# A change to a kernel

A Trainium2 kernel in raw Bass for eight cores. Each change is traced through the code before it is run; then its result is given, and at the end why.

## The inputs

From the reference program:

~~~python
kernel_name = 'mk_early_fusion_embed_d2_tok_img1024_r4_cbd2b0'
~~~

The reference program's inputs, by name, type and shape, before any split over the cores:

~~~text
x: float32 [4, 3, 224, 224]
x_txt: int32 [4, 512]
mask_BS_i1_0: int32 [4, 512]
L0_tok_weight: float32 [256, 768]
L0_tok_class_token: float32 [1, 1, 256]
L0_tok_pos_embedding: float32 [1, 1, 256]
L0_txt_emb: float32 [28, 256]
L0_txt_pca_lookup: float32 [28, 20]
L0_txt_proj_w: float32 [20, 256]
L0_txt_proj_b: float32 [256]
L0_txt_fus_w: float32 [512, 256]
L0_txt_fus_b: float32 [256]
L0_txt_ln_g: float32 [256]
L0_txt_ln_b: float32 [256]
L0_attn_Wqkv: float32 [256, 768]
L0_attn_Wproj: float32 [256, 256]
L0_attn_lambda_q1: float32 [128]
L0_attn_lambda_k1: float32 [128]
L0_attn_lambda_q2: float32 [128]
L0_attn_lambda_k2: float32 [128]
L0_ffn_w_gate: float32 [1024, 256]
L0_ffn_w_up: float32 [1024, 256]
L0_ffn_w_down: float32 [256, 1024]
L1_attn_Wq: float32 [16, 256, 64]
L1_attn_bq: float32 [16, 64]
L1_attn_Wk: float32 [16, 256, 64]
L1_attn_bk: float32 [16, 64]
L1_attn_Wv: float32 [16, 256, 64]
L1_attn_bv: float32 [16, 64]
L1_attn_Wc: float32 [1024, 256]
L1_attn_bc: float32 [256]
L1_ffn_norm1_w: float32 [256]
L1_ffn_w1: float32 [1024, 256]
L1_ffn_act_scale: float32 [1]
L1_ffn_act_bias: float32 [1]
L1_ffn_norm2_w: float32 [1024]
L1_ffn_w2: float32 [256, 1024]
~~~

## The kernel

This version passes the check below. Parts that the changes do not touch are left out, as marked.

~~~python
from contextlib import ExitStack
import concourse.bass as bass
from concourse import mybir
F32 = mybir.dt.float32
BF16 = mybir.dt.bfloat16
F32R = mybir.dt.float32r
I32 = mybir.dt.int32
ALU = mybir.AluOpType
ACT = mybir.ActivationFunctionType
AX = mybir.AxisListType
P = 128
NCORES = 8
# ... lines 13 to 21 left out
NT = -(-T // P)
TP = NT * P
TAIL = T - (NT - 1) * P
TILES = NT
D = 256
DC = D // P
FF = 1024
FC = FF // P
MAGIC = 12582912.0
# ... lines 31 to 37 left out
class Kernel:
    def __init__(self, nc, args, out, ctx):
        self.nc, self.a, self.out, self.ctx = nc, args, out, ctx
        self.stage = "all_"
        self.sems = []
        self.stored = self.sem(ctx, "output_stored")
# ... lines 44 to 47 left out
        self.identf = self.sb(ctx, "identf", [P, P], F32)
# ... lines 49 to 61 left out
        self.qs = dram("q_scratch", [TP, 512])
        self.kvs = dram("kv_scratch", [2, TP, 128])
# ... lines 64 to 68 left out
    def sem(self, ctx, name):
        made = ctx.enter_context(self.nc.semaphore(self.stage + name))
        self.sems.append(made.num)
        return made
    def place_attn1(self):
        ctx, self.stage = self.ctx, "all_"
# ... lines 75 to 79 left out
        self.late = [self.wv[:, :, :, :].rearrange("p c h d -> p (c h d)"), self.wc[:, :, :].rearrange("p m n -> p (m n)")]
# ... lines 81 to 84 left out
        ctx, self.stage = self.ctx, "all_"
# ... lines 86 to 89 left out
    def weight_parts(self, eng, m, s_upper, before, s_rest):
        both = ((self.wq, self.wq_parts), (self.wk, self.wk_parts))
        for w, parts in both:
            upper_part(eng, parts[0][:, m % 2, :, :, :], w[:, :, 2 * m:2 * m + 2, :]).then_inc(s_upper, 1)
        eng.wait_ge(s_upper, before + 2)
        for w, parts in both:
            rest_part(eng, parts[1][:, m % 2, :, :, :], w[:, :, 2 * m:2 * m + 2, :], parts[0][:, m % 2, :, :, :]).then_inc(s_rest, 1)
# ... lines 97 to 122 left out
    def load_late(self, sp):
        for n, i in enumerate(LATE):
            w = self.a[WEIGHTS[i]]
            sp.dma_start(self.late[n].rearrange("p (c n) -> p c n", n=w.shape[1]), w.rearrange("(c p) n -> p c n", p=P)).then_inc(self.s_late[n], 16)
# ... lines 127 to 134 left out
    def clear_semaphores(self):
        low, high = min(self.sems), max(self.sems) + 1
        assert len(set(self.sems)) == high - low
        with self.nc.Block() as block:
            @block.gpsimd
            def _(pool):
                pool.sem_clear(range(low, high))
WEIGHTS = ["L0_tok_weight", "L0_ffn_w_gate", "L0_ffn_w_up", "L0_ffn_w_down", "L1_ffn_w1", "L1_ffn_w2"]
# ... lines 143 to 146 left out
TEXT_AT = 1 + NPATCH
PATCH_ROWS = [(0, 0, 1 + HALF, 0, 1), (1, 96, P, 0, 1 + HALF), (1, 0, TEXT_AT - P, 1, 1 + HALF - P)]
XQ_LEAD = 1 + HALF - P // 2
class RawHeads:
    def __init__(self, k, ctx):
        k.stage = "raw_"
        self.raw = k.sb(ctx, "raw", [P, GROUPS, NT, 6, HD], F32)
        self.lam = k.sb(ctx, "lam", [P, 4, 128], F32)
        self.s_raw = [k.sem(ctx, f"loaded{g}") for g in range(GROUPS)]
        self.s_lam = k.sem(ctx, "lam_loaded")
        self.s_stored = k.sem(ctx, "projections_stored")
        self.stack = k.sb(ctx, "stack", [P, 2, NT, 5, ST], BF16)
        self.rest = k.sb(ctx, "rest", [P, 2, NT, 5, HD], F32)
        self.zero = k.sb(ctx, "zero", [P, 1], F32)
        self.mask = k.sb(ctx, "mask", [P, BANK_COLS], BF16)
        self.s_mask = k.sem(ctx, "masks")
        self.s_init, self.s_step, self.s_split = k.sem(ctx, "constants"), k.sem(ctx, "split_step"), k.sem(ctx, "split")
        self.rows = [m.rearrange("t (c d) -> (t c) d", d=HD) for m in (k.qs, k.kvs[0], k.kvs[1])]
    def load_rows(self, sp, g, n, rows, at):
        sp.dma_start(self.raw[:, g, :, n, :], rows[at:at + TP, :].rearrange("(c p) d -> p c d", p=P)).then_inc(self.s_raw[g], 16)
    def load_scores(self, sp, g):
        q_rows, k_rows, _ = self.rows
        for r in range(QH):
            self.load_rows(sp, g, r, q_rows, g * QH * T + r * T)
# ... lines 171 to 173 left out
    def constants(self, pool):
        causal_mask(pool, self.mask, self.s_mask)
        pool.memset(self.zero[:, :], 0.0).then_inc(self.s_init, 1)
        pool.memset(self.stack[:, :, :, 4, 96:98], 1.0).then_inc(self.s_init, 1)
# ... lines 178 to 184 stand in the diff
        part = lambda r, i: self.stack[:, s, :, r, i * HD:(i + 1) * HD]
        q, kk, both = slice(0, 4), slice(4, 5), slice(0, 5)
        if half != 1:
            eng.tensor_tensor(part(both, 0), x, zeros(5), ALU.add).then_inc(step, 1)
            eng.wait_ge(step, n + 1)
            eng.tensor_tensor(t1, x, part(both, 0), ALU.subtract).then_inc(step, 1)
            eng.wait_ge(step, n + 2)
            eng.tensor_tensor(part(both, 3), t1, zeros(5), ALU.add).then_inc(step, 1)
            eng.wait_ge(step, n + 3)
            eng.tensor_tensor(t2, t1, part(both, 3), ALU.subtract).then_inc(step, 1)
        if half == 0:
            return
        eng.wait_ge(step, n + 4)
        eng.tensor_tensor(part(q, 1), part(q, 0), zeros(4), ALU.add)
        eng.tensor_copy(part(q, 4), part(q, 0))
        eng.tensor_copy(part(q, 2), part(q, 3))
        eng.tensor_copy(part(q, 5), t2[:, :, q, :])
# ... lines 202 to 204 left out
        eng.tensor_copy(part(kk, 4), t2[:, :, kk, :]).then_inc(self.s_split, 1)
def tiles_read(g):
    return min(TILES, -(-(T * (g + 1) + TP - T) * HD // 128 // P))
class Front:
    def __init__(self, k, heads, ctx):
        k.stage = "front_"
        rows = [k.a[n].shape[0] // P for n in WEIGHTS[:W1]]
        cols = [k.a[n].shape[1] for n in WEIGHTS[:W1]]
        self.rows, self.cols = rows, cols
        self.x = k.sb(ctx, "x", [P, HALF * PATCH], F32)
        self.w = [k.sb(ctx, f"w{i}", [P, rows[i], cols[i]], F32) for i in range(W1)]
        self.tern = [k.sb(ctx, f"tern{i}", [P, rows[i], cols[i] + (P // 2 - PX_BLOCK if i == TOK else 0)], BF16) for i in range(W1)]
# ... lines 217 to 244 left out
        dve.wait_ge(self.s_rs, n + 1)
    def normed(self, k, dve, t):
# ... lines 247 to 252 stand in the diff
        queue.dma_start(front.w[i][:, :, :], k.a[WEIGHTS[i]].rearrange("(c p) n -> p c n", p=P)).then_inc(front.s_w[i], 16)
def stage_embed(k, front):
# ... lines 255 to 257 left out
    x, w, tern = front.x, front.w, front.tern
    with ExitStack() as ctx:
        sb = lambda n, s, t=F32: k.sb(ctx, n, s, t)
        ps = lambda n, s, t=F32: k.ps(ctx, n, s, t)
        sem = lambda n: k.sem(ctx, n)
# ... lines 263 to 316 left out
        with nc.Block() as block:
# ... lines 318 to 336 left out
            def _(pool):
                pool.memset(k.ident[:, :], 0.0).then_inc(s_zero, 1)
                pool.memset(k.identf[:, :], 0.0).then_inc(s_zero, 1)
                pool.wait_ge(s_zero, 2)
                for m in (k.ident, k.identf):
                    pool.affine_select(out=m[:, :], in_=m[:, :], compare_op=ALU.not_equal, fill=1.0,
                                       base=0, pattern=[[-1, P]], channel_multiplier=1).then_inc(s_id, 1)
                pool.memset(front.magic[:, :], MAGIC).then_inc(s_magic, 1)
# ... lines 345 to 350 left out
                pool.memset(tern[TOK][:, :, FEAT:], 0.0).then_inc(s_tpad, 1)
                pool.memset(moh[:, 0:1], 0.0).then_inc(s_tx, 1)
                pool.memset(moh[:, TXT + 1:TXT + 2], 0.0).then_inc(s_tx, 1)
                pool.iota(io_i[:, :], pattern=[[0, 1]], base=0, channel_multiplier=1).then_inc(s_tx, 1)
# ... lines 355 to 364 left out
                pool.tensor_tensor(mk[:, :], moh[:, 0:TXT], moh[:, 1:TXT + 1], ALU.add).then_inc(s_tx, 1)
                pool.wait_ge(s_tx, 9)
                pool.tensor_tensor(one_pass(win[:, LEAD:LEAD + TXT]), mk[:, :], moh[:, 2:TXT + 2], ALU.add).then_inc(s_win, 1)
                pool.wait_ge(s_pz, 1)
                for n, (_, _, _, _, off) in enumerate(PATCH_ROWS):
                    pool.affine_select(out=place[:, n, :], in_=place[:, n, :], compare_op=ALU.not_equal, fill=1.0,
                                       base=off, pattern=[[-1, P]], channel_multiplier=1).then_inc(s_place, 1)
# ... lines 372 to 433 left out
            def _(dve):
# ... lines 435 to 496 left out
                def text_rows(n, t0, t1):
# ... lines 498 to 503 left out
                    for t in range(t0, t1):
                        dve.wait_ge(s_nrm, t + 1)
                        at = TEXT_AT // P + t
# ... lines 507 to 527 left out
                for n, (_, r0, r1, tile, _) in reversed(list(enumerate(PATCH_ROWS))):
                    if n == 0:
                        dve.wait_ge(s_eo, len(PATCH_ROWS) - 1)
                    dve.scalar_tensor_tensor(out=k.h[r0:r1, tile, :], in0=ps_patch[n][r0:r1, :], scalar=dqh[r0:r1, n:n + 1],
                                             in1=(pos if n else pos0)[r0:r1, :], op0=ALU.mult, op1=ALU.add).then_inc(s_eo, 1)
            @block.tensor
            def _(pe):
# ... lines 535 to 539 left out
                pe.transpose(ps_tab[0:20, 128:128 + VOC], pca[:, :], k.identf[0:VOC, 0:VOC]).then_inc(s_trt, 1)
# ... lines 541 to 590 left out
                def patch_part(n, px):
                    half, r0, r1, _, off = PATCH_ROWS[n]
                    at = 0 if n != 1 else P // 2
# ... lines 594 to 615 left out
def weight_unit(dve, k, front, which, ps_sum, s_tot, s_unit):
    lo, hi = which[0], which[-1] + 1
    dve.wait_ge(s_tot, 1)
    for i in which:
        dve.tensor_scalar(k.unit[:, i:i + 1], ps_sum[:, i:i + 1], 1.0 / (front.rows[i] * P * front.cols[i]), QEPS,
# ... lines 621 to 634 left out
def norm_recip(dve, tiles, sd, rstd, s_sd, s_rs):
    dve.wait_ge(s_sd, 1)
# ... lines 637 to 643 stand in the diff
HD = 16
LAST = T - 512
# ... lines 646 to 650 left out
Q_END = [min(at + rows, T) for at, rows in zip(Q_AT, Q_ROWS)]
A_TILES = [[(5, 0, 512, 0)], [(4, 0, Q_AT[4], 0)], [(3, 0, Q_END[3], 0)], [(2, 0, Q_END[2], 0), (4, Q_AT[4], P, Q_END[2])],
# ... lines 653 to 655 left out
AU = len(A_TILES)
B_TILES = [[(0, 0, 512, 0)], [(1, 128, 384, 0), (3, 384, 128, 384)], [(2, 256, 256, 0), (0, 512, LAST, 256)],
           [(1, 512, LAST, 0), (2, 512, LAST, LAST), (5, 640, TAIL, 2 * LAST)], [(3, 512, LAST, 0), (4, 512, LAST, LAST)]]
B_COLS = [sum(x[2] for x in t) for t in B_TILES]
B_AT = [sum(B_COLS[:n]) for n in range(len(B_TILES))]
PT_COLS = sum(B_COLS)
PIECES = sorted(((j, q, n, B_AT[u] + c) for u, t in enumerate(B_TILES) for j, q, n, c in t), key=lambda x: (x[1] >= 512, x[0]))
DIAGONAL = [n for n, (j, q, _, _) in enumerate(PIECES) if q == j * P]
# ... lines 664 to 669 stand in the diff
    pool.wait_ge(s, 1)
    pool.affine_select(out=mask[:, MASK_AT:], in_=mask[:, MASK_AT:], compare_op=ALU.is_ge, fill=NEG, base=0,
                       pattern=[[-1, P]], channel_multiplier=1).then_inc(s, 1)
# ... lines 673 to 677 left out
def stage_qkv(k, front):
    nc, a = k.nc, k.a
    k.stage = "qkv_"
    w, tern, heads = front.w, front.tern, front.heads
    with ExitStack() as ctx:
        sb = lambda n, s, t=F32: k.sb(ctx, n, s, t)
        sem = lambda n: k.sem(ctx, n)
# ... lines 685 to 692 left out
        s_tr, s_xT, s_mm, s_oq, s_okv = sem("turned"), sem("xT_ready"), sem("projected"), sem("q_out"), sem("kv_out")
        s_stored = heads.s_stored
# ... lines 695 to 697 left out
        jobs = wide_jobs(GATE, k.gateT) + wide_jobs(UP, k.upT) + tall_jobs(DOWN, k.downT)
        jobs_after = lambda t: [n for n in (2 * t - 2, 2 * t - 1) if 0 <= n < len(jobs)]
        with nc.Block() as block:
            @block.sync
            def _(sp):
                for i, t in enumerate(TILE_ORDER):
                    sp.wait_ge(s_oq, i + 1)
                    sp.wait_ge(s_okv, i + 1)
# ... lines 706 to 716 stand in the diff
                heads.constants(pool)
                heads.split(pool, 0, heads.s_step, 1)
            @block.vector
            def _(dve):
# ... lines 721 to 725 left out
                for i, t in enumerate(TILE_ORDER):
# ... lines 727 to 734 left out
                    if i < len(order):
                        dve.wait_ge(s_mag, i + 1)
                        dve.tensor_scalar(w[order[i]][:, :, :], w[order[i]][:, :, :], -MAGIC, 1.0, ALU.add, ALU.min).then_inc(s_min, 1)
                        dve.wait_ge(s_min, i + 1)
                        dve.tensor_scalar(tern[order[i]][:, :, :], w[order[i]][:, :, :], -1.0, None, ALU.max).then_inc(s_tern, 1)
                    for n in jobs_after(i)[1:2]:
                        dve.wait_ge(s_wt, n + 1)
                        dve.tensor_copy(jobs[n][2], ps_w[:, n % 2, :]).then_inc(s_wev[1], 1)
# ... lines 743 to 746 left out
            def _(act):
                def x_out(t):
# ... lines 749 to 751 left out
                    act.activation(xT[:, t % 2, :], ps_x[:, t % 2, 0:D], ACT.Copy).then_inc(s_xT, 1)
# ... lines 753 to 756 left out
                def weights_out(n):
                    act.wait_ge(s_wt, n + 1)
                    act.activation(jobs[n][2], ps_w[:, n % 2, :], ACT.Copy).then_inc(s_wev[0], 1)
# ... lines 760 to 762 left out
                for i, t in enumerate(TILE_ORDER):
# ... lines 764 to 768 left out
                    act.activation(o[:, t, 0:512], ps_q[:, i % 2, :], ACT.Copy).then_inc(s_oq, 1)
# ... lines 770 to 774 left out
            def _(pe):
# ... lines 776 to 797 left out
                def turn_weights(n):
                    i, blocks, _ = jobs[n]
                    pe.wait_ge(s_tern, order.index(i) + 1)
# ... lines 801 to 815 left out
def stage_heads(k, front):
    nc, a = k.nc, k.a
    k.stage = "heads_"
    with ExitStack() as ctx:
        sb = lambda n, s, t=F32: k.sb(ctx, n, s, t)
        sem = lambda n: k.sem(ctx, n)
# ... lines 822 to 824 left out
        qT = sb("qT", [ST, QH, TP], BF16)
# ... lines 826 to 829 left out
        e = sb("e", [P, 2, QH, PT_COLS])
        oT = sb("oT", [P, TP])
        rc, w = sb("rc", [P, 2, NT, QH]), sb("w", [P, 2, NT, QH, HD])
        lam = front.lam
        lt = sb("lt", [P, 8])
        coef = sb("coef", [P, QH])
        zero, s_split = front.zero, front.s_split
        mask = front.mask
        psA = k.ps(ctx, "psA", [P, 3, 512], F32)
        psB = k.ps(ctx, "psB", [P, 2, 512], F32)
# ... lines 840 to 852 stand in the diff
            @block.sync
# ... lines 854 to 860 stand in the diff
                k.load_late(sp)
            @block.gpsimd
            def _(pool):
# ... lines 864 to 866 left out
                pool.memset(k.late_magic[:, :], MAGIC)
                def add_pairs(g, s):
                    for half, (c0, c1) in enumerate(((0, 4), (4, 6))):
                        pool.wait_ge(s_on, 2 * g + half + 1)
                        x = w[:, s, c0:c1, :, :].rearrange("p c (n two) d -> p c n two d", two=2)
                        pool.tensor_tensor(k.att[:, c0:c1, g * 32:(g + 1) * 32].rearrange("p c (n d) -> p c n d", n=2),
                                           x[:, :, :, 0, :], x[:, :, :, 1, :], ALU.add).then_inc(s_att, 1)
                front.split(pool, 1, front.s_step)
                pool.wait_ge(s_init, 2)
# ... lines 876 to 891 stand in the diff
                        front.split(pool, g + 2, front.s_step)
                    if g >= 2:
                        add_pairs(g - 2, s)
                for g in range(NG + 2):
                    period(g)
            @block.scalar
            def _(act):
                def q_out(n, r):
                    act.wait_ge(s_Q, n + 1)
                    act.activation(qT[0:96, r, :], psQ[0:96, 0:TP], ACT.Copy).then_inc(s_qT, 1)
                def m_out(n, r):
                    act.wait_ge(s_M, n + 1)
                    act.activation(qT[96:98, r, 0:T + 1], psMb[96:98, 0:T + 1], ACT.Copy).then_inc(s_mT, 1)
                for n in range(3):
                    q_out(n, n)
                m_out(0, 0)
# ... lines 908 to 914 stand in the diff
                            act.wait_ge(s_lt, 2)
                            act.activation(lt[:, 2:4], lt[:, 0:2], ACT.Exp).then_inc(s_le, 1)
                        for u in range(5):
                            act.wait_ge(s_B, 5 * n + u + 1)
                            act.activation(e[:, s, r, B_AT[u]:B_AT[u] + B_COLS[u]], psB[:, (r + u) % 2, 0:B_COLS[u]], ACT.Exp,
                                           scale=HD ** -0.5).then_inc(s_exp, 1)
                            if u == 1 and (n + 3 < 4 * NG):
                                q_out(n + 3, (r + 3) % 4)
                            if u == M_STEP - 1 and (n + 1 < 4 * NG):
                                m_out(n + 1, (r + 1) % 4)
                act.wait_ge(front.s_stored, 32 * TILES)
                for g in range(NG):
                    period(g)
                for n, unread in enumerate((k.w1T, k.w2T)):
                    act.wait_ge(k.s_late[n], 16)
                    act.activation(unread[:, :, :].rearrange("p a b -> p (a b)"), k.late[n], ACT.Abs, accum_out=k.late_sum[:, n:n + 1]).then_inc(s_lsum, 1)
            @block.vector
            def _(dve):
                dve.memset(negm[:, :, :], 0.0).then_inc(s_initv, 1)
                dve.memset(oT[:, T:TP], 1.0).then_inc(s_initv, 1)
                dve.wait_ge(s_initv, 2)
                def lambda_sums():
                    dve.wait_ge(front.s_lam, 64)
                    lv = lam[:, :, :].rearrange("p (m two) n -> p m two n", two=2)
                    dve.tensor_tensor(lv[:, :, 0, :], lv[:, :, 0, :], lv[:, :, 1, :], ALU.mult).then_inc(s_lt, 1)
                    dve.wait_ge(s_lt, 1)
                    dve.tensor_reduce(lt[:, 0:2], lv[:, :, 0, :], AX.X, ALU.add).then_inc(s_lt, 1)
                def lambda_factors():
                    dve.wait_ge(s_le, 1)
                    dve.tensor_tensor(lt[:, 4:5], lt[:, 2:3], lt[:, 3:4], ALU.subtract).then_inc(s_lt, 1)
                    dve.memset(coef[:, :], 1.0 - LAMBDA_INIT).then_inc(s_lt, 1)
                    dve.wait_ge(s_lt, 4)
                    dve.tensor_scalar(lt[:, 5:6], lt[:, 4:5], LAMBDA_INIT, -(1.0 - LAMBDA_INIT), ALU.add, ALU.mult).then_inc(s_lt, 1)
                    dve.wait_ge(s_lt, 5)
# ... lines 949 to 951 left out
                def maxima(n, s, between):
                    if n == 0:
                        dve.wait_ge(front.s_mask, 2)
                    for u, tile in enumerate(A_TILES):
                        dve.wait_ge(s_A, AU * n + u + 1)
                        for i, k0, cols, at in tile:
# ... lines 958 to 961 left out
                            else:
                                end = MASK_AT + Q_END[i] - Q_AT[i]
                                if k0:
                                    dve.wait_ge(s_max, AU * n + FAR_UNIT[i] + 1)
                                last = dve.tensor_tensor_reduce(masked[0:rows, M_AT[i]:M_AT[i] + cols], scores, mask[0:rows, end - cols:end], -1.0, far if k0 else 3e38,
                                                                ALU.add, ALU.min, negm[0:rows, s, i:i + 1])
                        last.then_inc(s_max, 1)
                        between(u)
                def negate(n, s, u):
                    if u == 0:
                        dve.wait_ge(s_max, AU * n + AU)
                        if n >= 2:
                            dve.wait_ge(s_M, n - 1)
                        dve.tensor_copy(mS[:, s, :, 0], negm[:, s, :]).then_inc(s_mh, 1)
                    if u == 1:
# ... lines 977 to 984 stand in the diff
                    dve.wait_ge(s_K, g + 1)
# ... lines 986 to 992 stand in the diff
                        dve.tensor_tensor(rc[:, 1, c0:c1, :], rc[:, 0, c0:c1, :],
                                          coef[:, :].unsqueeze(1).to_broadcast([P, c1 - c0, QH]), ALU.mult).then_inc(s_rc2, 1)
                        dve.wait_ge(s_rc2, 2 * g + half + 1)
                        dve.wait_ge(s_att, 2 * g + 2)
                        dve.tensor_tensor(w[:, s, c0:c1, :, :], o[:, :, :, 0:HD],
                                          rc[:, 1, c0:c1, :].unsqueeze(3).to_broadcast([P, c1 - c0, QH, HD]), ALU.mult).then_inc(s_on, 1)
# ... lines 999 to 1001 left out
                def period(g):
                    s = g % 2
                    for r in range(QH):
                        n = 4 * g + r
                        def between(u):
                            if n + 1 < 4 * NG:
                                negate(n + 1, (r + 1) % 2, u)
                            if r == 0 and u in (2, 4) and (g >= 2):
                                o_copy(g - 2, u // 2 - 1)
                        if n + 2 < 4 * NG:
                            maxima(n + 2, r % 2, between)
                        elif n + 1 < 4 * NG or r == 0:
                            for u in range(5):
                                between(u)
                        if r in (1, 2) and (g >= 2):
                            o_out(g - 2, s, r - 1)
                        if r == 0 and (g + 1 < NG):
                            k_out(g + 1, 1 - s)
                        if n == 1:
# ... lines 1021 to 1028 stand in the diff
                    dve.tensor_scalar(k.unit[:, i:i + 1], psB[:, 0, n:n + 1], 1.0 / (rows * cols), QEPS, ALU.mult, ALU.max).then_inc(s_lunit, 1)
                dve.wait_ge(s_lunit, 2)
                dve.reciprocal(k.late_scale[:, :], k.unit[:, W1:W2 + 1])
            @block.tensor
            def _(pe):
# ... lines 1034 to 1046 left out
                        last = pe.transpose(psMb[96:98, Q_AT[c]:Q_AT[c] + rows], mS[0:rows, s, c, :], k.ident[0:rows, 0:rows])
                    last.then_inc(s_M, 1)
# ... lines 1049 to 1055 stand in the diff
                        pe.wait_ge(s_qT, n + 1)
                    bank = (AU * n + u) % 3
                    if AU * n + u >= 3:
                        pe.wait_ge(s_max, AU * n + u - 2)
                    for i, k0, cols, at in A_TILES[u]:
                        rows = Q_ROWS[i]
                        last = pe.matmul(psA[0:rows, bank, at:at + cols], qT[0:96, r, Q_AT[i]:Q_AT[i] + rows], kT[0:96, s, k0:k0 + cols],
                                         start=True, stop=True)
                    last.then_inc(s_A, 1)
                def scores_b(n, r, s, u):
                    if u == 0:
                        pe.wait_ge(s_mT, n + 1)
                    if 5 * n + u >= 2:
                        pe.wait_ge(s_exp, 5 * n + u - 1)
                    for j, q0, cols, at in B_TILES[u]:
                        last = pe.matmul(psB[:, (r + u) % 2, at:at + cols], kT[:, s, j * P:(j + 1) * P], qT[:, r, q0:q0 + cols],
                                         start=True, stop=True)
                    last.then_inc(s_B, 1)
                def pv(g, s, piece):
                    j, q0, cols, at = PIECES[piece]
                    if piece == 0:
                        pe.wait_ge(s_vc, g + 1)
                        pe.wait_ge(s_exp, 20 * g + 20)
# ... lines 1079 to 1091 stand in the diff
                pe.wait_ge(s_initv, 2)
                pe.wait_ge(s_kT, 1)
                turn_q(0, 0)
                for n in range(2):
                    for u in range(AU):
# ... lines 1097 to 1100 left out
                def period(g):
                    s = g % 2
                    has_b, has_pv, has_o = g < NG, 1 <= g <= NG, g >= 2
                    for r in range(QH):
                        n = 4 * g + r
                        has_a, has_m, has_q = n + 2 < 4 * NG, n + 1 < 4 * NG, n + 3 < 4 * NG
# ... lines 1107 to 1109 left out
                        for u in range(1, 6):
# ... lines 1111 to 1114 left out
                            if u == 2 and has_m and has_o and r in (2, 3):
                                pe.wait_ge(s_on, 2 * (g - 2) + r - 1)
# ... lines 1117 to 1123 left out
                            if has_pv and 0 <= u - PV_STEP < PIECES_AT[r + 1] - PIECES_AT[r]:
                                pv(g - 1, 1 - s, PIECES_AT[r] + u - PV_STEP)
                        if r == 0 and (g + 1 < NG):
                            pe.wait_ge(s_qT, n + 4)
                            pe.wait_ge(s_mT, n + 2)
                            turn_k(g + 1, 1 - s)
                        if r in (1, 2) and has_o:
                            if has_q:
                                pe.wait_ge(s_qT, n + 4)
                            if has_m:
                                pe.wait_ge(s_mT, n + 2)
                            elif r == 2 or g > NG:
# ... lines 1136 to 1143 stand in the diff
Z_EARLY = P * T // D // P
Z_BANK = [t % 3 for t in range(TILES)]
LATE_BEHIND = (3, 5)
def stage_proj(k):
    nc, a = k.nc, k.a
    k.stage = "proj_"
    with ExitStack() as ctx:
        sb = lambda n, s, t=F32: k.sb(ctx, n, s, t)
        sem = lambda n: k.sem(ctx, n)
        wp = k.wp
        aT, yT = sb("aT", [P, DC, TP]), sb("yT", [P, DC, T])
        z, zT = sb("z", [P, TILES, D]), sb("zT", [P, TILES, D])
        st6 = sb("st6", [P, TILES, 6])
        psT = k.ps(ctx, "psT", [P, 4, 512], F32)
        psY = k.ps(ctx, "psY", [P, 4, 512], F32)
        tern = sb("tern", [P, 2, 2048], BF16)
        jobs = wide_jobs(0, k.w1T) + tall_jobs(1, k.w2T)
        psW = [psT[:, bank, :].bitcast(BF16) for bank in (3, 2, 3, 3)]
        s_lmag, s_lmin, s_ltern, s_lt, s_lev = sem("late_rounded"), sem("late_clipped_above"), sem("late_tern_ready"), sem("late_turned"), sem("late_out")
        s_tail = sem("tail_zeroed")
        s_T, s_aT, s_Y, s_yT = sem("turned"), [sem(f"aT_ready{c}") for c in range(DC)], sem("projected"), [sem(f"yT_ready{c}") for c in range(DC)]
        s_st = [sem(f"y_stored{c}") for c in range(DC)]
        s_z = [sem(f"z_loaded{i}") for i in range(TILES)]
# ... lines 1167 to 1170 left out
        with nc.Block() as block:
            @block.sync
            def _(sp):
                flat = k.ys[0:T, :].rearrange("t n -> (t n)").rearrange("(c p t) -> p c t", c=DC, p=P)
# ... lines 1175 to 1180 stand in the diff
                            continue
                        rows = min(P, T - t * P)
# ... lines 1183 to 1185 left out
            @block.gpsimd
            def _(pool):
# ... lines 1188 to 1198 stand in the diff
                    dve.wait_ge(s_iota, 1)
                    dve.tensor_copy(row_f[:, :], row_i[:, :]).then_inc(s_rowf, 1)
                    dve.wait_ge(s_rowf, 1)
                    dve.tensor_scalar(k.perm[:, :, :], k.slot_row[:, :, :], row_f[:, 0:1], None, ALU.is_equal).then_inc(s_perm, 1)
                    for n in range(2):
                        dve.tensor_scalar(k.later[:, n, :], k.slot_row[:, n, :], k.slot_col[:, n:n + 1], NEG, ALU.is_lt, ALU.mult).then_inc(s_later, 1)
                    dve.memset(k.sel[:, :], 0.0).then_inc(s_later, 1)
                    dve.wait_ge(s_later, 3)
                    dve.wait_ge(s_perm, 1)
                    dve.tensor_copy(k.sel[:, 0:OWN_TAIL], k.perm[:, 1, 0:OWN_TAIL]).then_inc(s_perm, 1)
# ... lines 1209 to 1221 stand in the diff
                    dve.wait_ge(s_h, t + 1)
                    dve.bn_stats(st6[:, t, :], k.h[:, t, :]).then_inc(s_bn, 1)
                    dve.wait_ge(s_bn, t + 1)
                    dve.bn_aggr(k.mv[:, t, :], st6[:, t, :]).then_inc(s_mv, 1)
            @block.scalar
            def _(act):
                act.wait_ge(s_T, 1)
                act.activation(aT[:, 0, :].rearrange("p (two n) -> p two n", two=2), psT[:, 0:2, 0:TP // 2], ACT.Copy).then_inc(s_aT[0], 1)
                def round_up(n):
                    act.activation(k.late[n], k.late[n], ACT.Identity, bias=k.late_magic[:, 0:1], scale=k.late_scale[:, n:n + 1]).then_inc(s_lmag, 1)
                round_up(0)
                for c in range(DC):
# ... lines 1234 to 1239 stand in the diff
                    if t in LATE_BEHIND:
                        n = 2 + LATE_BEHIND.index(t)
                        act.wait_ge(s_lt, n + 1)
                        act.activation(jobs[n][2], psW[n], ACT.Copy).then_inc(s_lev, 1)
                act.wait_ge(s_mv, TILES)
                act.activation(k.sd[:, :], k.mv[:, :, 1], ACT.Sqrt, bias=k.epsc[:, 0:1]).then_inc(s_sd, 1)
            @block.tensor
            def _(pe):
                half = NT // 2
                for c in range(DC):
                    for t in range(NT):
                        last = pe.transpose(psT[:, 2 * c + t // half, t % half * P:(t % half + 1) * P], k.att[:, t, c * P:(c + 1) * P], k.identf[:, :])
# ... lines 1252 to 1261 left out
                def turn_late(n):
                    pe.wait_ge(s_ltern, jobs[n][0] + 1)
# ... lines 1264 to 1266 left out
                    last.then_inc(s_lt, 1)
                def turn(t):
                    pe.wait_ge(s_z[t], 16)
                    if t == 2:
                        pe.wait_ge(s_lev, 2)
# ... lines 1272 to 1286 left out
                for t in range(TILES):
# ... lines 1288 to 1290 left out
                    if t + 1 in LATE_BEHIND:
                        n = 2 + LATE_BEHIND.index(t + 1)
                        pe.wait_ge(s_lev, n)
                        turn_late(n)
def stage_ffn(k, second):
# ... lines 1296 to 1298 left out
    with ExitStack() as ctx:
        sb = lambda n, s, t=F32: k.sb(ctx, n, s, t)
        sem = lambda n: k.sem(ctx, n)
# ... lines 1302 to 1333 left out
        s_r2, s_out = sem("rstd_squared"), k.stored
# ... lines 1335 to 1337 left out
        with nc.Block() as block:
# ... lines 1339 to 1348 left out
            def _(dve):
# ... lines 1350 to 1400 left out
                def hidden(t, s):
                    for half in range(2):
                        cols = slice(512 * half, 512 * half + 512)
# ... lines 1404 to 1416 left out
                def units(t, s, between):
# ... lines 1418 to 1421 left out
                    if second:
                        dve.wait_ge(s_rt, t + 1)
                        dve.reciprocal(c(5), c(4)).then_inc(s_am, 1)
                        factor, base = c(5), 2 * t + 2
                    else:
                        factor, base = cB[:, tt], t + 1
# ... lines 1428 to 1441 left out
                def last_hidden():
# ... lines 1443 to 1445 left out
                    for half in range(2):
                        cols = slice(512 * half, 512 * half + 512)
# ... lines 1448 to 1650 left out
BANK = 512
# ... lines 1652 to 1655 left out
    if it in (0, PAIRS - 1):
        return FIRST_ORDER if it == 0 else LAST_ORDER
    return [what for what in ORDER if what != "v" or it < PAIRS - 2]
S_BANK = [(0, 2), (0, 2), (0, 1), (2, 3), (0, 1), (2, 3)]
# ... lines 1660 to 1674 left out
def stage_attn1(k, heads):
    nc, a = k.nc, k.a
    k.stage = "attn1_"
    with ExitStack() as ctx:
        sb = lambda n, s, t=F32: k.sb(ctx, n, s, t)
        sem = lambda n: k.sem(ctx, n)
# ... lines 1681 to 1708 left out
        s_S, s_max, s_exp, s_rcp, s_vp = sem("scores"), sem("maxima"), sem("exps"), sem("recips"), sem("vp_ready")
        s_pv, s_hT, s_W, s_h = sem("pv"), sem("hT_ready"), sem("out_projected"), sem("h_added")
# ... lines 1711 to 1725 left out
        with nc.Block() as block:
# ... lines 1727 to 1811 left out
            def _(dve):
# ... lines 1813 to 1816 left out
                for t in range(TILES):
                    cols = slice(t * P, (t + 1) * P)
# ... lines 1819 to 1889 left out
            def _(pe):
# ... lines 1891 to 1905 left out
                def scores(it, s, j):
# ... lines 1907 to 1915 left out
                    at = [BANK * S_BANK[j][hh] + scores_at(j) for hh in range(2)]
# ... lines 1917 to 1962 left out
                def pv(it, s, j):
                    if j == 0:
                        pe.wait_ge(s_vp, it)
                        if it >= 2:
                            pe.wait_ge(s_hT, it - 1)
                    rows = K_ROWS[j]
                    for hh in range(2):
                        last = pe.matmul(psO[DK * hh:DK * hh + DK, OWN * j:OWN_T], vp[0:rows, hh, j, :], e[0:rows, s, hh, E_AT[j]:E_AT[j] + Q_OWN[j]],
                                         start=(j == 0), stop=(j == NT - 1))
                    if j == NT - 1:
                        last.then_inc(s_pv, 1)
# ... lines 1974 to 2030 left out
    last = [t for t in own if t < TAIL] + [TAIL - 1] * parity + [t for t in other if t < TAIL - parity]
# ... lines 2032 to 2058 left out
        rows = joined[core // 2, parity::2]
        rows[:, :] = r.results[core]["out_0"][0:rows.shape[0]]
    return joined
~~~

## The check

Each version is built for the chip and then run in the instruction-level simulator with its race detector on. The run must end, and the outputs must be finite and agree with the reference within bounds. A version can fail by a data race, a semaphore race, a deadlock, NaN or inf, wrong values, a read of memory that it has not written, or a refusal by the build. The simulator fills memory that was never written with NaN and refuses most reads of bytes that still belong to an earlier tile.

## Change 1, to the kernel above

~~~diff
--- before.py
+++ after.py
@@ -178,7 +178,7 @@
         pool.wait_ge(self.s_init, 2)
     def split(self, eng, g, step, half=None):
         s, n = g % 2, 4 * g
-        eng.wait_ge(self.s_raw[g], 96 if tiles_read(g) > EARLY_TILES else 80)
+        eng.wait_ge(self.s_raw[g], 80 if g in LOAD_BEHIND else 96)
         zeros = lambda n: self.zero[:, :].unsqueeze(2).unsqueeze(3).to_broadcast([P, NT, n, HD])
         x = self.raw[:, g, :, 0:5, :]
         t1, t2 = [self.rest[:, i, :, :, :] for i in range(2)]
@@ -247,6 +247,8 @@
         dve.tensor_scalar(self.xn[:, t, :], k.h[:, t, :], self.mv[:, t, 0:1], self.rstd[:, t:t + 1], ALU.subtract, ALU.mult).then_inc(self.s_xn, 1)
 BATCHES = ((2, 4), (0, 2), (4, 6))
 SPLIT_BEHIND = 3
+LOAD_BEHIND = {0: 1, 1: 3}
+STORED_BEFORE = {0: 2, 1: 3}
 TILE_ORDER = (2, 0, 1, 3, 4, 5)
 def load_ffn_weights(k, front, queue):
     for i in FFN_WEIGHTS:
@@ -637,7 +639,6 @@
     dve.reciprocal(rstd[:, 0:tiles], sd[:, 0:tiles]).then_inc(s_rs, 1)
     dve.wait_ge(s_rs, 1)
 GROUPS = 8
-EARLY_TILES = 1
 ST = 98
 NG = GROUPS
 QH = 4
@@ -664,6 +665,7 @@
 PIECES_AT = [0, 0, 4, 7, 10]
 PV_STEP = 1
 M_STEP = 3
+TURN_BEHIND = 7
 MASK_AT = BANK_COLS - P
 def causal_mask(pool, mask, s):
     pool.memset(mask[:, :], 0.0).then_inc(s, 1)
@@ -706,11 +708,9 @@
                     rows = slice(t * P, (t + 1) * P)
                     sp.dma_start(k.qs[rows, :], o[:, t, 0:512]).then_inc(s_stored, 16)
                     sp.dma_start(k.kvs[:, rows, :].rearrange("two p n -> p two n"), o[:, t, 512:768].rearrange("p (two n) -> p two n", two=2)).then_inc(s_stored, 16)
-                    if t >= EARLY_TILES:
-                        continue
-                    sp.wait_ge(s_stored, 32 * (i + 1))
                     for g in range(GROUPS):
-                        if tiles_read(g) == t + 1:
+                        if LOAD_BEHIND.get(g) == i:
+                            sp.wait_ge(s_stored, 32 * STORED_BEFORE[g])
                             heads.load_scores(sp, g)
             @block.gpsimd
             def _(pool):
@@ -840,13 +840,14 @@
         psO = k.ps(ctx, "psO", [P, 2, 512], F32)
         psM = k.ps(ctx, "psM", [P, 512], F32)
         psQ = psMb = psM[:, :].bitcast(BF16)
+        turned = lambda g, half: {(NG - 2, 1): psA[:, 0, :], (NG - 1, 0): psA[:, 1, :], (NG - 1, 1): psA[:, 2, :]}.get((g, half), psM)
         s_lt, s_le, s_coef = sem("lam_step"), sem("lam_exp"), sem("coef_ready")
         s_init, s_initv = sem("constants_pool"), sem("constants_dve")
         s_vc = sem("v_copied")
         s_K, s_kT, s_Q, s_qT, s_M, s_mT = sem("k_turned"), sem("kT_ready"), sem("q_turned"), sem("qT_ready"), sem("m_turned"), sem("mT_ready")
         s_A, s_max, s_mh, s_mS = sem("scoresA"), sem("maxed"), sem("m_high"), sem("mS_ready")
         s_B, s_exp, s_pv, s_oT, s_oturn, s_on = sem("scoresB"), sem("exps"), sem("pv"), sem("oT_ready"), sem("o_turned"), sem("o_read")
-        s_sel = sem("diagonal_cut")
+        s_sel, s_sel3 = sem("diagonal_cut"), sem("diagonal_cut_first_heads")
         s_lsum, s_ltot, s_lunit = sem("late_sums"), sem("late_totals"), sem("late_unit_step")
         s_rc1, s_rc2, s_att = sem("recip"), sem("coefs"), sem("att_written")
         with nc.Block() as block:
@@ -854,7 +855,7 @@
             def _(sp):
                 sp.wait_ge(front.s_stored, 32 * TILES)
                 for g in range(GROUPS):
-                    if tiles_read(g) > EARLY_TILES:
+                    if g not in LOAD_BEHIND:
                         front.load_scores(sp, g)
                     front.load_values(sp, g)
                 k.load_attn1(sp)
@@ -876,16 +877,24 @@
                 def period(g):
                     s = g % 2
                     if 1 <= g <= NG:
-                        pool.wait_ge(s_exp, 20 * g)
-                        for piece in DIAGONAL:
-                            _, _, cols, at = PIECES[piece]
-                            block = e[:, 1 - s, :, at:at + min(P, cols)]
-                            pool.affine_select(out=block, in_=block, compare_op=ALU.is_ge, fill=0.0, base=0,
-                                               pattern=[[0, QH], [1, min(P, cols)]], channel_multiplier=-1).then_inc(s_sel, 1)
+                        def cut(r0, r1, signal):
+                            for piece in DIAGONAL:
+                                _, _, cols, at = PIECES[piece]
+                                block = e[:, 1 - s, r0:r1, at:at + min(P, cols)]
+                                pool.affine_select(out=block, in_=block, compare_op=ALU.is_ge, fill=0.0, base=0,
+                                                   pattern=[[0, r1 - r0], [1, min(P, cols)]], channel_multiplier=-1).then_inc(signal, 1)
+                        if g < NG:
+                            pool.wait_ge(s_exp, 20 * g)
+                            cut(0, QH, s_sel)
+                        else:
+                            pool.wait_ge(s_exp, 20 * g - 5)
+                            cut(0, QH - 1, s_sel3)
+                            pool.wait_ge(s_exp, 20 * g)
+                            cut(QH - 1, QH, s_sel)
                     if g < NG:
                         pool.wait_ge(front.s_raw[g], 96)
                         if g >= 2:
-                            pool.wait_ge(s_pv, g - 1)
+                            pool.wait_ge(s_pv, 2 * g - 2)
                         pool.tensor_tensor(v[:, s, :, 0:HD], raw[:, g, :, 5, :], zero[:, :].unsqueeze(2).to_broadcast([P, NT, HD]), ALU.add).then_inc(s_vc, 1)
                     if g + 2 < NG:
                         pool.wait_ge(s_Q, 4 * g + 4)
@@ -908,7 +917,7 @@
                 def period(g):
                     s = g % 2
                     if g >= 2:
-                        act.wait_ge(s_pv, g - 1)
+                        act.wait_ge(s_pv, 2 * g - 2)
                     for r in range(QH):
                         n = 4 * g + r
                         if n == 3:
@@ -977,8 +986,7 @@
                         dve.wait_ge(s_mh, n + 1)
                         dve.tensor_tensor(mS[:, s, :, 1], negm[:, s, :], mS[:, s, :, 0], ALU.subtract).then_inc(s_mS, 1)
                 def o_copy(g, half):
-                    if half == 0:
-                        dve.wait_ge(s_pv, g + 1)
+                    dve.wait_ge(s_pv, 2 * g + half + 1)
                     c0, c1 = ((0, 512), (512, T))[half]
                     dve.tensor_copy(oT[:, c0:c1], psO[:, half, 0:c1 - c0]).then_inc(s_oT, 1)
                 def k_out(g, s):
@@ -986,7 +994,7 @@
                     dve.tensor_copy(kT[:, s, :], psQ[0:ST, 0:TP]).then_inc(s_kT, 1)
                 def o_out(g, s, half):
                     for c0, c1 in (((0, 4), (4, 6))[half],):
-                        o = psM[:, 0:(c1 - c0) * P].rearrange("p (c r d) -> p c r d", r=QH, d=32)
+                        o = turned(g, half)[:, 0:(c1 - c0) * P].rearrange("p (c r d) -> p c r d", r=QH, d=32)
                         dve.wait_ge(s_oturn, 2 * g + half + 1)
                         dve.reciprocal(rc[:, 0, c0:c1, :], o[:, :, :, 16]).then_inc(s_rc1, 1)
                         dve.wait_ge(s_rc1, 2 * g + half + 1)
@@ -1021,8 +1029,11 @@
                             lambda_sums()
                         if n == 4:
                             lambda_factors()
-                for g in range(NG + 2):
+                for g in range(NG + 1):
                     period(g)
+                for half in range(2):
+                    o_copy(NG - 1, half)
+                    o_out(NG - 1, (NG - 1) % 2, half)
                 dve.wait_ge(s_ltot, 1)
                 for n, i in enumerate(LATE):
                     rows, cols = k.a[WEIGHTS[i]].shape
@@ -1049,7 +1060,7 @@
                 def turn_o(g, half):
                     c0, c1 = ((0, 4), (4, 6))[half]
                     for c in range(c0, c1):
-                        last = pe.transpose(psM[:, (c - c0) * P:(c - c0 + 1) * P], oT[:, c * P:(c + 1) * P], k.identf[:, :])
+                        last = pe.transpose(turned(g, half)[:, (c - c0) * P:(c - c0 + 1) * P], oT[:, c * P:(c + 1) * P], k.identf[:, :])
                     last.then_inc(s_oturn, 1)
                 def a_tile(n, r, s, u):
                     if u == 0:
@@ -1079,13 +1090,15 @@
                         if g >= 1:
                             pe.wait_ge(s_oT, 2 * g)
                     if q0 == j * P:
+                        if g == NG - 1:
+                            pe.wait_ge(s_sel3, DIAGONAL.index(piece) + 1)
                         pe.wait_ge(s_sel, NT * g + DIAGONAL.index(piece) + 1)
                     bank, c0 = q0 // 512, q0 % 512
                     final = piece == len(PIECES) - 1 or PIECES[piece + 1][1] // 512 != bank
                     for r in range(QH):
                         last = pe.matmul(psO[32 * r:32 * r + 32, bank, c0:c0 + cols], v[:, s, j, :], e[:, s, r, at:at + cols],
                                          start=(j == 0), stop=final)
-                    if piece == len(PIECES) - 1:
+                    if final:
                         last.then_inc(s_pv, 1)
                 turn_k(0, 0)
                 pe.wait_ge(s_init, 2)
@@ -1136,8 +1149,22 @@
                                 pe.wait_ge(s_on, 2 * (g - 2) + r - 1)
                             pe.wait_ge(s_oT, 2 * (g - 2) + r)
                             turn_o(g - 2, r - 1)
-                for g in range(NG + 2):
+                for g in range(NG):
                     period(g)
+                pe.wait_ge(s_qT, 4 * NG)
+                pe.wait_ge(s_mT, 4 * NG)
+                pe.wait_ge(s_max, 4 * NG * AU)
+                pe.wait_ge(s_on, 2 * (NG - 3) + 2)
+                for half in range(2):
+                    pe.wait_ge(s_oT, 2 * (NG - 2) + half + 1)
+                    turn_o(NG - 2, half)
+                for piece in range(len(PIECES)):
+                    pv(NG - 1, (NG - 1) % 2, piece)
+                    if piece == TURN_BEHIND:
+                        pe.wait_ge(s_oT, 2 * NG - 1)
+                        turn_o(NG - 1, 0)
+                pe.wait_ge(s_oT, 2 * NG)
+                turn_o(NG - 1, 1)
                 pe.wait_ge(s_lsum, 2)
                 pe.matmul(psB[:, 0, 0:2], k.onesf[:, :], k.late_sum[:, :], start=True, stop=True).then_inc(s_ltot, 1)
 Y_PIECES = ((0, 512), (512, T))
@@ -1175,6 +1202,7 @@
                 for c in range(DC):
                     sp.wait_ge(s_yT[c], len(Y_PIECES))
                     sp.dma_start(flat[:, c, :], yT[:, c, :]).then_inc(s_st[c], 16)
+                for c in range(DC):
                     sp.wait_ge(s_st[c], 16)
                     for t in range(TILES):
                         if (t >= Z_EARLY) != (c > 0):
@@ -1188,11 +1216,6 @@
                 pool.iota(row_i[:, :], pattern=[[0, 1]], base=0, channel_multiplier=1).then_inc(s_iota, 1)
                 for m in range(2):
                     k.weight_parts(pool, m, s_upper, 2 * m, s_rest)
-                for n in range(2):
-                    pool.wait_ge(s_lmag, n + 1)
-                    pool.tensor_scalar(k.late[n], k.late[n], -MAGIC, 1.0, ALU.add, ALU.min).then_inc(s_lmin, 1)
-                    pool.wait_ge(s_lmin, n + 1)
-                    pool.tensor_scalar(tern[:, n, :], k.late[n], -1.0, None, ALU.max).then_inc(s_ltern, 1)
             @block.vector
             def _(dve):
                 def slot_masks():
@@ -1209,13 +1232,19 @@
                 dve.memset(z[:, TILES - 1, :], 0.0).then_inc(s_tail, 1)
                 dve.wait_ge(s_T, 2)
                 dve.tensor_copy(aT[:, 1, :].rearrange("p (two n) -> p two n", two=2), psT[:, 2:4, 0:TP // 2]).then_inc(s_aT[1], 1)
+                def clip_above(n):
+                    dve.wait_ge(s_lmag, n + 1)
+                    dve.tensor_scalar(k.late[n], k.late[n], -MAGIC, 1.0, ALU.add, ALU.min).then_inc(s_lmin, 1)
+                def clip_below(n):
+                    dve.wait_ge(s_lmin, n + 1)
+                    dve.tensor_scalar(tern[:, n, :], k.late[n], -1.0, None, ALU.max).then_inc(s_ltern, 1)
+                slot_masks()
                 for c in range(DC):
                     dve.wait_ge(s_Y, 2 * c + 1)
                     dve.tensor_copy(yT[:, c, 0:512], psY[:, 2 * c, :]).then_inc(s_yT[c], 1)
-                slot_masks()
-                for n in range(2):
-                    dve.wait_ge(s_lt, n + 1)
-                    dve.tensor_copy(jobs[n][2], psW[n]).then_inc(s_lev, 1)
+                    clip_below(0) if c else clip_above(0)
+                clip_above(1)
+                clip_below(1)
                 for t in range(TILES):
                     dve.wait_ge(s_mm, t + 1)
                     dve.tensor_tensor(k.h[:, t, :], k.h[:, t, :], psY[:, t % 4, 0:D], ALU.add).then_inc(s_h, 1)
@@ -1234,6 +1263,9 @@
                     act.wait_ge(s_Y, 2 * c + 2)
                     act.activation(yT[:, c, 512:T], psY[:, 2 * c + 1, 0:T - 512], ACT.Copy).then_inc(s_yT[c], 1)
                 round_up(1)
+                for n in range(2):
+                    act.wait_ge(s_lt, n + 1)
+                    act.activation(jobs[n][2], psW[n], ACT.Copy).then_inc(s_lev, 1)
                 for t in range(TILES):
                     act.wait_ge(s_zt, t + 1)
                     act.activation(zT[:, t, :], psT[:, Z_BANK[t], 0:D], ACT.Copy).then_inc(s_zT, 1)
~~~

### Trace

1. The diff, in order.
- `split`: its wait on `s_raw[g]` becomes 80 for g in `LOAD_BEHIND` (0 and 1), else 96.
- New `LOAD_BEHIND = {0: 1, 1: 3}` and `STORED_BEFORE = {0: 2, 1: 3}`; `EARLY_TILES` goes; `TURN_BEHIND = 7` is added.
- qkv sync: score loads of groups 0 and 1 follow the stores at i=1 and i=3, behind waits on `s_stored`.
- heads: `turned` sends the last transposes to `psA` banks; `s_sel3` is added; group 1's scores are no longer loaded here, its values still are.
- heads Pool: `cut` is split for the last group. Waits on `s_pv` become 2g-2.
- heads DVE and PE: `s_pv` is counted per bank, and the tail is written out.
- proj: both y stores go out before either wait; the clips move from Pool to DVE; the copies of jobs 0 and 1 move to ACT.

2. `s_pv` counts. `PIECES` has four pieces with q<512 (j=0..3), then six with q>=512 (j=0..5). `final` is true at pieces 3 and 9, so there are two increments per group. For g=2, ACT and Pool wait for 2, which is all of group 0; for g=7 they wait for 12, groups 0 to 5. `o_copy(g, half)` waits for 2g+half+1: 1, 2, ..., 15, 16. Each bank is complete when it is read, and `pv` piece 0 waits `s_oT >= 2*g` before overwriting. These counts agree.

3. The last cut. With NG=8, Pool waits for `s_exp` 155, which covers heads n<=30, and cuts r=0..2 of slot 1. ACT may still be writing r=3, a disjoint range. At 160 Pool cuts r=3. Each signal gets six increments: `s_sel3` ends at 6 and `s_sel` at 48. The diagonal pieces are 0,1,2,3,8,9, and `pv` waits for index+1 on both. The pattern `[[0, r1 - r0], [1, ...]]` matches the 3 x cols and 1 x cols slices. Closed.

4. Can the PE tail stall against DVE? DVE period 8 copies group 6 (`s_oT` 13, 14), needing `s_pv` 13 and 14 from PE period 7. PE then turns group 6 and runs pieces 0 to 7. Piece 3 gives `s_pv` 15, DVE raises `s_oT` to 15, and `pe.wait_ge(s_oT, 2 * NG - 1)` passes. Turn (7,0) makes `s_oturn` 15, DVE reads it, and then waits for `s_pv` 16. PE pieces 8 and 9 need nothing from that DVE step. `s_oT` 16 then releases the last turn. No cycle shows.

5. Do the new PSUM homes collide? Turn (6,0) uses `psM` after `s_qT` 32, `s_mT` 32 and `s_on` 12, so its readers are done. Turns (6,1), (7,0), (7,1) use `psA` banks 0, 1, 2 after `s_max` reaches 4*NG*AU, so all score reads are done. DVE reads one bank while PE writes another. Overwriting `oT` for group 7 follows `o_out(6, ..., 1)`, which has waited for `s_oturn` 14. Closed.

6. The qkv loads, run by hand. `TILE_ORDER` is 2,0,1,3,4,5, and each trip issues two stores adding 16 each to `s_stored`. At i=1, 64 is the total issued and `sp.wait_ge(s_stored, 32 * 2)` waits for 64, so all four DMAs have landed. Group 0 lies in tile 0: its K span ends by row TP=768, at eight rows per token, hence token 96. That wait is exact.

7. At i=3 the queue first issues tile 3's two stores, making eight DMAs and a possible total of 128. Then comes `sp.wait_ge(s_stored, 32 * 3)`, that is 96. Is 96 proof that tiles 2, 0 and 1 are stored? Four stores had landed at i=1 (64), so 32 of the 64 increments of four DMAs, tile 1's two and tile 3's two, must arrive. Tile 3's 32 can supply them, or a mixture can. The Trainium skill ("DMA: Bandwidth & Descriptors") says that completion is not FIFO per issuing engine, and warns that with DMAs in flight on one semaphore a later one's engine completions can fill an earlier one's count. The shared queue does not close the question.

8. Does group 1 need tile 1? Its K rows begin at T and run TP rows at eight per token. T lies between 640 and 768, so the read ends between tokens 176 and 192. That is inside tile 1 (tokens 128 to 255). Tile 1's stores are therefore exactly the ones the 96 does not prove. The removed code would have loaded group 1 only after `wait_ge(front.s_stored, 32 * TILES)`, where 192 is the whole total. The suspicion stands: different increments can meet this wait.

9. `split` for group 1. Five score loads (four q, one k) give 80 on `s_raw[1]`, and the values load brings it to 96. `front.split(pool, 1, front.s_step)` runs in `stage_heads`, where sync issues `front.load_values(sp, g)` for g=0,1 once the stores are done. No printed line orders that sixth DMA after Pool's wait for 80. Four score loads plus the values load also make 80. Group 0's `split` runs in the qkv Block, which ends before the heads load, so its 80 was exact. For g=1 the earlier text asked for 96, since its `tiles_read` is 2. If the sixth can land before one of the five, this is a second wait that different increments can satisfy; in that case Pool reads a `raw` slice while its DMA is still writing. Pool's later wait for 96 follows the split and cannot protect it.

10. Proj. DVE clips job input 0 between the two yT copies, then input 1. ACT's `round_up(1)` follows its yT copies, and DVE waits for `s_lmag` 2 only after its own, so neither holds the other. The clips read and write SBUF, legal on DVE. ACT copies `psW` after `s_lt` and raises `s_lev` to 2 for the z turns. The y stores keep one semaphore per c, and each z load waits for its own. The PE lines that issue the first late turns are left out; no fault shows in the printed ones.

11. Weighing. The attention tail, the largest rewrite, closes on counts and banks. One DMA wait does not: 96 with 128 issued on `s_stored`; 80 on `s_raw[1]`, with a sixth DMA possibly in flight, is left open. The 96 is partial on every schedule, since tile 3's stores are always issued before the wait. Whether wrong bytes are read depends on timing, but the ambiguity itself is what a semaphore race means. The forecast is a semaphore race in the qkv stage. The remaining doubt is whether the simulator treats one queue's completions as ordered.

Verdict before the run: it fails with a semaphore race (chance of passing: 30 in 100).

### Result

The version failed with a semaphore race.

~~~text
SemaphoreRace: SP (I-530) waits for semaphore $115 raw_projections_stored >= 96, which can be met by SP (I-523) (incremented it to 80), SP (I-524) (incremented it to 96) and also by SP (I-527) (incremented it to 112), SP (I-528) (incremented it to 128): on hardware the wait may pass after either.
~~~

## Trying a fix

Step 7 found this: I-523 and I-524 are tile 1's stores, I-527 and I-528 tile 3's, so 96 is partial. The wait must count all eight stores, 128, which keeps the loads behind i=3. Step 9's 80 on `s_raw[1]` is changed to 96 with it.

~~~diff
--- before.py
+++ after.py
@@ -179,5 +179,5 @@
     def split(self, eng, g, step, half=None):
         s, n = g % 2, 4 * g
-        eng.wait_ge(self.s_raw[g], 80 if g in LOAD_BEHIND else 96)
+        eng.wait_ge(self.s_raw[g], 80 if g == 0 else 96)
         zeros = lambda n: self.zero[:, :].unsqueeze(2).unsqueeze(3).to_broadcast([P, NT, n, HD])
         x = self.raw[:, g, :, 0:5, :]
@@ -249,5 +249,5 @@
 SPLIT_BEHIND = 3
 LOAD_BEHIND = {0: 1, 1: 3}
-STORED_BEFORE = {0: 2, 1: 3}
+STORED_BEFORE = {0: 2, 1: 4}
 TILE_ORDER = (2, 0, 1, 3, 4, 5)
 def load_ffn_weights(k, front, queue):
~~~

At i=3 exactly 128 has been issued on `s_stored`, and tile 4's stores follow the wait, so no other increment can meet it. Group 1's split counts all six loads, whose last is issued in `stage_heads` without waiting for Pool, so no deadlock arises. Group 0 keeps its exact 64 and 80. The remaining risk is a second fault in the rewritten attention tail or in proj, where some lines are left out; the printed counts agree. Chance of passing: 82 in 100.

The patched version passed the check.

The run confirms that 128 at i=3 leaves no other way to meet that wait, though the patched version was not run on a chip. The patch cures the fault, but group 1's loads now also wait for tile 3's stores. "The wait must count all eight stores" is too strong: waiting for 96 at i=2 would be exact too. The change of `s_raw[1]` to 96 was not tested alone, and gives up splitting before the values land.

## Why change 1 failed

The rule behind the message: a wait must not be satisfiable by an increment that it did not count, unless that increment is ordered after the wait or after the increments that it counted. Before the change, group 1's scores loaded only behind `wait_ge(front.s_stored, 32 * TILES)`, the whole total. The DMA page supplies the chip side: DMAs in flight on one semaphore fill each other's count. A chip could thus read stale `kvs` or `qs` rows, so it could be harmed too (not run).

The trace in hindsight. Step 7 decided it, and its count holds: 128 possible against a wait for 96. Step 8 correctly ties those increments to tile 1's rows.

Step 3 is loose in "waits for index+1 on both": that is the count on `s_sel3`, while the wait on `s_sel` is `NT * g` higher, 43 to 48 for the last group. Its conclusion stands.

Step 10 is false in "clips job input 0 between the two yT copies": only `clip_above(0)` lies between them, while `clip_below(0)` follows the second copy. It also rested partly on left-out PE lines.

Step 9's arithmetic, 64 + 16 = 80, holds, and no printed line orders the sixth load after Pool's wait. The failing run's message does not name that wait, and the patched version changed it together with the first, so no run shown settles whether the checker would report it. The failing run settles step 11's doubt for this wait: the checker does not treat the completions of these stores, issued on one queue, as ordered.

To carry over. When a change lets a wait on a shared DMA semaphore run behind newer DMAs on that semaphore, compare its threshold with everything issued by then. A threshold below that total does not prove that the earlier DMAs landed, unless the newer DMAs were issued only after a wait had proved that the earlier ones had landed. Tile 3's stores were issued with no such wait for tile 1's.
